# A change to a kernel

A Trainium2 kernel in Tile. Each change is traced through the code before it is run; then its result is given, and at the end why.

## The inputs

From the reference program:

~~~python
kernel_name = 'mk_gps_d2_gnn_r16_9b443a'
~~~

The reference program's inputs, by name, type and shape:

~~~text
x: float32 [625, 1024]
src: int32 [10000]
dst: int32 [10000]
L0_gnn_rms_w: float32 [1024]
L0_gnn_W_down: float32 [1024, 256]
L0_gnn_Wl: float32 [256, 256]
L0_gnn_Wr: float32 [256, 256]
L0_gnn_att: float32 [4, 64]
L0_gnn_W_up: float32 [256, 1024]
L0_mix_W_q: float32 [1024, 1024]
L0_mix_b_q: float32 [1024]
L0_mix_W_k: float32 [1024, 1024]
L0_mix_b_k: float32 [1024]
L0_mix_W_v: float32 [1024, 1024]
L0_mix_b_v: float32 [1024]
L0_mix_W_o: float32 [1024, 1024]
L0_mix_b_o: float32 [1024]
L0_ffn_w_gate: float32 [256, 1024]
L0_ffn_w_up: float32 [256, 1024]
L0_ffn_w_down: float32 [1024, 256]
L1_gnn_W_self0: float32 [1024, 1024]
L1_gnn_W_neigh0: float32 [1024, 1024]
L1_gnn_b0: float32 [1024]
L1_gnn_W_self1: float32 [1024, 1024]
L1_gnn_W_neigh1: float32 [1024, 1024]
L1_gnn_b1: float32 [1024]
L1_mix_Wq: float32 [1024, 1024]
L1_mix_bq: float32 [1024]
L1_mix_Wk: float32 [1024, 1024]
L1_mix_bk: float32 [1024]
L1_mix_Wv: float32 [1024, 1024]
L1_mix_bv: float32 [1024]
L1_mix_Wo: float32 [1024, 1024]
L1_mix_bo: float32 [1024]
L1_ffn_g1: float32 [1024]
L1_ffn_g2: float32 [1024]
L1_ffn_Wq: float32 [1024, 1024]
L1_ffn_Wkc: float32 [256, 1024]
L1_ffn_Wvc: float32 [256, 1024]
L1_ffn_Wo: float32 [1024, 1024]
L1_ffn_Wr: float32 [8, 1024]
L1_ffn_expert_bias: float32 [8]
L1_ffn_sW1: float32 [1024, 1024]
L1_ffn_sW2: float32 [1024, 1024]
L1_ffn_sW3: float32 [1024, 1024]
L1_ffn_eW1: float32 [8, 1024, 1024]
L1_ffn_eW2: float32 [8, 1024, 1024]
L1_ffn_eW3: float32 [8, 1024, 1024]
~~~

## The kernel

This version passes the check below. Parts that the changes do not touch are left out, as marked.

~~~python
from contextlib import ExitStack
import concourse.bass as bass
import concourse.tile as tile
from concourse import mybir
from concourse.masks import make_identity
from concourse._compat import with_exitstack
FP = mybir.dt.float32
BF = mybir.dt.bfloat16
HF = mybir.dt.float16
FR = mybir.dt.float32r
I32 = mybir.dt.int32
AF = mybir.ActivationFunctionType
ALU = mybir.AluOpType
AX = mybir.AxisListType
PSUM = bass.MemoryType.PSUM
DRAM = bass.MemoryType.DRAM
N = 625
NT = 5
P = 125
NP = 626
HN = 313
E = 10000
ET = E // P
EN = -(-E // 128)
EF = E // 128
ER = E - EF * 128
# ... lines 27 to 34 stand in the diff
LEAST, MOST = 1.0e-22, 1.0e16
MAGIC = 12582912.0
BIG = 1.5 * 2.0**35
def gps_kernel(tc: tile.TileContext, w: dict, out: bass.AP):
    again = attempt(tc, w, out, False)
    with tc.If(again > 0):
        attempt(tc, w, out, True)
@with_exitstack
def attempt(ctx: ExitStack, tc: tile.TileContext, w: dict, out: bass.AP, shifted: bool):
    nc = tc.nc
    const = ctx.enter_context(tc.tile_pool(name="const", bufs=1))
    dram = ctx.enter_context(tc.tile_pool(name="dram", bufs=1, space=DRAM))
    psums = []
    def ps1(name):
        pool, n = psums[-1]
        return pool.tile([128, 512], FP, tag="ps1", name=name, bufs=n)
    def ps2(name):
        return psums[-1][0].tile([128, 2, 512], FP, tag="ps2", name=name, bufs=3)
    ident = const.tile([128, 128], FP, name="ident")
    make_identity(nc, ident)
# ... lines 55 to 66 left out
    def test(col, src, n, pool):
        p, f = src.shape
        lo = pool.tile([128, n], FP, tag="lo", name="lo", bufs=1)[0:p, 0:f]
        hi = pool.tile([128, n], FP, tag="hi", name="hi", bufs=1)[0:p, 0:f]
        nc.vector.tensor_scalar(lo, src, LEAST, None, op0=ALU.is_ge)
        nc.vector.tensor_scalar(hi, src, MOST, None, op0=ALU.is_le)
        nc.vector.tensor_tensor(lo, lo, hi, op=ALU.mult)
        nc.vector.tensor_reduce(inside[0:p, col:col + 1], lo, AX.X, ALU.min)
    turn = [0]
    def copy(dst, src):
        turn[0] ^= 1
        if turn[0]:
            nc.vector.tensor_copy(dst, src)
        else:
            nc.scalar.activation(dst, src, AF.Copy)
    def rows(pool, src, lo, n, tag, bufs=2):
        t = pool.tile([128, n], FP, tag=tag, name=tag, bufs=bufs)
        nc.sync.dma_start(out=t, in_=src[:, lo:lo + n].to_broadcast([128, n]))
        return t
    class Half:
        def __init__(self, pool, src, c, tag="w", padded=None, now=True):
            v = src.rearrange("(k p) n -> p k n", p=128)
            self.parts = []
            def load():
                i = len(self.parts)
                t = pool.tile([128, 4, 512], FP, tag=tag, name="w", padded_shape=padded)
                self.parts.append(t)
                return nc.sync.dma_start(out=t, in_=v[:, 4 * i:4 * i + 4, c * 512:(c + 1) * 512])
            self.load = lambda: behind(load(), latest["pe"])
            if now:
                load()
                load()
        def __call__(self, k, lo=0, n=512):
            return self.parts[k // 4][:, k % 4, lo:lo + n]
    def group(dst, pairs):
        for i, (lhsT, rhs) in enumerate(pairs):
            made = nc.tensor.matmul(dst, lhsT=lhsT, rhs=rhs, start=(i == 0), stop=(i == len(pairs) - 1))
        latest["pe"] = made.ins.name
    class Quarter:
        def __init__(self, lo, *parts, n=256):
            self.tiles = {}
            self.n = n
            self.source = {name: [(src, k, lo + 512 * (name[1] == "2")) for src, k in parts[int(name[0]) - 1]]
                           for name in ("11", "12", "21", "22")}
        def room(self, name):
            self.tiles[name] = wpool.tile([128, 2048 // self.n, self.n], FP, tag="w",
                                          name="wq" + name)
        def load(self, *names):
            for name in names:
                self.room(name)
                at = 0
                for src, k, lo in self.source[name]:
                    n = k.stop - k.start
                    nc.sync.dma_start(out=self.tiles[name][:, at:at + n, :],
                                      in_=w[src].rearrange("(k p) n -> p k n", p=128)[:, k, lo:lo + self.n])
                    at += n
        def mix(self, dst, a, b, op):
            nc.vector.tensor_tensor(self.tiles[dst], self.tiles[a], self.tiles[b], op=op)
        def third(self):
            self.mix("12", "22", "12", ALU.subtract)
        def second(self):
            self.mix("2", "12", "11", ALU.add)
        def first(self):
            self.mix("11", "22", "2", ALU.subtract)
        def fourth(self):
            self.mix("21", "21", "2", ALU.subtract)
    def add(dst, a, b):
        nc.vector.tensor_tensor(dst, a, b, op=ALU.add)
    latest = {}
    def behind(ins, name):
        tc.add_manual_dep(ins.ins, name, mybir.DependencyInfo(mybir.DependencyClass.Sync,
                                                              mybir.DependencyReason.DATA), reason="pace")
        return ins
    def feat(name, pairs):
        p = ps2(name)
        for h in range(2):
            group(p[:, h, :HN], [(a, b[:, h * HN:(h + 1) * HN]) for a, b in pairs])
        return p[:, :, :HN]
    def halves(ap):
        return ap.rearrange("p (h n) -> p h n", h=2)
    def nodes(t):
        return slice(t * P, (t + 1) * P)
    def pad(T):
        nc.vector.memset(T[:, :, N:NP], 0.0)
    def transpose_in(T, t, src, finish=None):
        for h in range(2):
            p = ps1("ptr").rearrange("p (c n) -> p c n", c=4)
            for c in range(4):
                k = 4 * h + c
                nc.tensor.transpose(p[:, c, :P], src[:, k * 128:(k + 1) * 128], ident[:P, :P])
            dst = T[:, 4 * h:4 * h + 4, nodes(t)]
            if finish is None:
                copy(dst, p[:, :, :P])
            else:
                finish(dst, p[:, :, :P], h)
    def rows_dma(eng, dst, src):
        return [eng.dma_start(out=dst[lo:hi], in_=src[lo:hi]) for lo, hi in ((0, 112), (112, P))]
# ... lines 164 to 185 left out
    wpool = graph.enter_context(tc.tile_pool(name="w", bufs=6))
    big = graph.enter_context(tc.tile_pool(name="big", bufs=2))
    midp = graph.enter_context(tc.tile_pool(name="mid", bufs=4))
# ... lines 189 to 191 left out
    hand.enter_context(tc.manual_schedule(engines={
        mybir.EngineType.PE, mybir.EngineType.DVE, mybir.EngineType.Activation,
        mybir.EngineType.Pool, mybir.EngineType.SP}))
    do = Stream()
    hold = {}
    def mid(shape, name):
        return midp.tile(shape, FP, tag="mid", name=name)
    def bigT(name):
        return big.tile([128, KC, NP], FP, tag="big", name=name, padded_shape=[128, KC, 640])
    class LinearAttention:
# ... lines 202 to 208 left out
        def bias(self, src, c, tag):
            t = mix.tile([128, 512], FP, tag=tag, name=tag, bufs=1)
            self.rows_on.dma_start(out=t, in_=src[:, c * 512:(c + 1) * 512].to_broadcast([128, 512]))
            return t
        def weights(self, c):
            self.wk, self.wv = (Half(wpool, w[self.names[i]], c) for i in (1, 3))
        def biases(self, c):
            self.bk, self.bv = (self.bias(w[self.names[i]], c, tag) for i, tag in ((2, "bk_t"), (4, "bv_t")))
        def half(self, c, loaded=False, biased=False):
# ... lines 218 to 221 left out
            self.kf = mid([P, NT, 512], "kf")
            self.v = mid([P, NT, 4, 129], "v")
            nc.gpsimd.memset(self.v[:, :, :, 128:129], 1.0)
            self.kv.append(mix.tile([128, 4, 256], FP, tag="kv", name="kv", bufs=2))
        def key(self, t):
            kf, bk, wk = self.kf, self.bk, self.wk
            def pe():
                hold["pk", t] = ps2("pk")[:, 0, :] if self.large else ps1("pk")
                group(hold["pk", t][:P], [(self.xnT[:, k, nodes(t)], wk(k)) for k in range(KC)])
# ... lines 231 to 242 left out
        def value(self, t):
            v, bv, wv = self.v, self.bv, self.wv
            def pe():
                hold["pv", t] = ps2("pv")[:, 0, :] if self.large else ps1("pv")
                group(hold["pv", t][:P], [(self.xnT[:, k, nodes(t)], wv(k)) for k in range(KC)])
# ... lines 248 to 253 left out
        def states(self):
            kf, v, kv = self.kf, self.v, self.kv[-1]
            raw = mix.tile([128, 4, 129], FP, tag="raw", name="raw", bufs=1)
            def state(a):
                def pe():
                    hold["pkv", a] = ps1("pkv")
                    group(hold["pkv", a][:, :129], [(kf[:, t, a * 128:(a + 1) * 128], v[:, t, a, :])
# ... lines 261 to 263 left out
                def after2():
                    mask = blockmask.unsqueeze(1).to_broadcast([128, 4, 128])
                    nc.vector.tensor_tensor(kv[:, :, 0:128], raw[:, :, 0:128], mask, op=ALU.mult)
                    nc.vector.tensor_tensor(kv[:, :, 128:256], raw[:, :, 128:129].to_broadcast([128, 4, 128]), mask,
# ... lines 268 to 300 left out
    with ExitStack() as st0:
# ... lines 302 to 306 left out
        with ExitStack() as edges:
            pool = edges.enter_context(tc.tile_pool(name="l0e", bufs=1))
            psA = edges.enter_context(ExitStack())
            psums.append((psA.enter_context(tc.tile_pool(name="psA", bufs=1, space=PSUM)), 3))
            xin = big.tile([P, NT, D], FP, tag="big", name="xin")
# ... lines 312 to 332 left out
            nc.gpsimd.iota(places, pattern=[[1, NP]], base=0, channel_multiplier=0,
                           allow_small_or_imprecise_dtypes=True)
# ... lines 335 to 347 left out
            at = pool.tile([128, EN], I32, name="at")
# ... lines 349 to 364 left out
            part = dict(done=0, held=0)
# ... lines 366 to 374 left out
            def count():
                if part["held"] or part["done"] == EN:
                    return False
                lo, hi, t = counting[part["done"]]
# ... lines 379 to 384 left out
                def pe():
                    od, os = hold["hot"]
                    if t == lo:
                        part["pc"] = psums[-1][0].tile([128, NT, 512], FP, tag="pct", name="pct", bufs=1)
                    for j in range(NT):
                        made = nc.tensor.matmul(part["pc"][:P, j, :HN], lhsT=os[:, nodes(j)],
# ... lines 391 to 484 left out
            ring = big.tile([128, 10, 940], BF, tag="big", name="ring", padded_shape=[128, 10, 1024])
# ... lines 486 to 503 left out
            def gather(g, j, side):
                lo, n, p = groups[g]
                if j == 0 and side == 0:
                    ab[g] = [pool.tile([128, G, 256], FP, tag=k, name=k, bufs=5) for k in ("ga", "gb")]
                if j < n:
                    src, ix = ((xl_d, si), (xr_d, di))[side]
                    got = nc.gpsimd.indirect_dma_start(
                        out=ab[g][side][0:p, j, :], out_offset=None, in_=src[:, :],
                        in_offset=bass.IndirectOffsetOnAxis(ap=ix[0:p, lo + j:lo + j + 1], axis=0))
                    if j == 0 and side == 0 and "pe" in latest:
                        behind(got, latest["pe"])
            def score_group(g):
                lo, n, p = groups[g]
# ... lines 517 to 521 left out
            def scatter(last):
                if chunks and chunks[0][0] <= min(last, beat["raised"] - 1):
                    g, j = chunks.pop(0)
                    lo, n, p = groups[g]
# ... lines 526 to 562 left out
            def raise_all(last):
                while beat["raised"] <= min(last, beat["scored"] - 1):
                    lo, n, p = groups[beat["raised"]]
# ... lines 566 to 625 left out
            def mixed(t, ks=range(KC), keep=None, then=None, paced=True, cs=(0, 1)):
                for c in cs:
                    def pe(c=c):
                        if c == 0 and ks[0] == 0:
                            hold["px", t] = ps2("px1")
                        for k in ks:
                            made = nc.tensor.matmul(hold["px", t][:P, c, :], lhsT=oT[:, k, nodes(t)], rhs=wo[c](k),
# ... lines 633 to 689 left out
            made = [gu[:, :, 0:256], gu[:, :, 256:512], dn]
# ... lines 691 to 959 left out
    sage = mixed_up.enter_context(tc.tile_pool(name="sage", bufs=1, reuse_waits="tile"))
# ... lines 961 to 964 left out
    def degrees():
# ... lines 966 to 968 left out
        if not shifted:
            most = sage.tile([128, 1], FP, name="most")
# ... lines 971 to 974 left out
            nc.vector.tensor_tensor(inside[:, 1:2], inside[:, 1:2], most, op=ALU.mult)
    def inverses():
        def on_partitions():
            own = mix.tile([P, NP], FP, tag="qe", name="own", bufs=1)[:, 0:N].rearrange("p (t n) -> p t n", t=NT)
            nc.vector.tensor_tensor(own, dinv[:P, 0:N].rearrange("p (t n) -> p t n", t=NT),
                                    ident[:P, :P].unsqueeze(1).to_broadcast([P, NT, P]), op=ALU.mult)
            nc.vector.tensor_reduce(dinvT, own, AX.X, ALU.add)
        return [lambda: nc.vector.reciprocal(dinv, dinv), on_partitions]
    def split(src, high, low):
        nc.scalar.activation(high, src, AF.Copy)
        if not shifted:
            nc.vector.tensor_tensor(low, src, high.bitcast(FP), op=ALU.subtract)
# ... lines 987 to 994 left out
    xnh = [[midp.tile([P, NT, 512], NUM, tag="mid", name="xnh") for i in range(2)]]
    def rows_of(c, t):
# ... lines 997 to 1000 left out
        nc.vector.tensor_scalar(xh, x[:, t, c * 512:(c + 1) * 512], mv1[:, t, 0:1],
                                rs1[:, t:t + 1], op0=ALU.subtract, op1=ALU.mult)
# ... lines 1003 to 1013 left out
    xnh.append([midp.tile([P, NT, 512], NUM, tag="mid", name="xnh"), sage.tile([P, NT, 512], NUM, name="xnl")])
# ... lines 1015 to 1020 left out
    every = slice(0, KC)
    front, back = slice(0, 4), slice(4, KC)
    quarters = [Quarter(256 * i, [(a, every)], [(b, every)]) for a, b in (("W_self0", "W_neigh0"), ("W_self1", "L1_Wo"))
                for i in range(2)] + [Quarter(0, [("W_neigh1", front)], [("W_neigh1", back)], n=512)]
    def seven_products(i, p1, p2, p6, p7, p4, p5, p3, between={}):
        now, then = quarters[i], quarters[i + 1] if i + 1 < len(quarters) else None
        def other(name):
# ... lines 1028 to 1034 left out
        other(1)
        p2()
        now.first()
        other(2)
        p6()
        now.fourth()
        other(6)
# ... lines 1042 to 1044 left out
        other(7)
# ... lines 1046 to 1048 left out
        other(4)
# ... lines 1050 to 1054 left out
        other(5)
# ... lines 1056 to 1060 left out
    for k in range(KC):
# ... lines 1062 to 1067 left out
        if k % 4 == 0:
            meanT.append(mid([128, 4, NP], "meanT"))
        def pe():
            p = hold["pa"] = ps2("pa")
            for h in range(2):
                group(p[:, h, 0:HN + 1], [(xp[:, s, k % 4 * 128:k % 4 * 128 + 128],
                                           CTr[:, s, h * (HN - 1):h * (HN - 1) + HN + 1])
                                          for xp in xnh[k // 4][:1 if shifted else 2] for s in range(NT)])
        def after(k=k):
            m = meanT[k // 4][:, k % 4, :]
            for h in range(2):
                nc.vector.tensor_tensor(m[:, h * HN:(h + 1) * HN], hold["pa"][:, h, h:h + HN],
                                        dinv[:, h * HN:(h + 1) * HN], op=ALU.mult)
# ... lines 1081 to 1085 left out
    hT = [mid([128, 4, NP], "hT") for i in range(2)]
    b_t = [spool.tile([128, D], FP, name=f"b_t{i}") for i in range(2)]
    for b, name in zip(b_t, ("b1", "L1_bo")):
        nc.gpsimd.dma_start(out=b, in_=w[name].to_broadcast([128, D]))
    S1, S2, S4 = (spool.tile([128, KC, HN], FP, name=f"S{i}") for i in (1, 2, 4))
    head, tail = slice(0, HN), slice(HN, NP)
    S3 = xnT1[:, :, tail]
    def four(f):
        for j in range(2):
            f(slice(4 * j, 4 * j + 4), meanT[j])
    def sum1(k, mean):
        nc.vector.tensor_tensor(S1[:, k, :], xnT1[:, k, tail], mean[:, :, tail], op=ALU.add)
    def sum2(k, mean):
        nc.vector.tensor_tensor(S2[:, k, :], S1[:, k, :], xnT1[:, k, head], op=ALU.subtract)
    def sum3(k, mean):
        nc.vector.tensor_tensor(S3[:, k, :], xnT1[:, k, head], xnT1[:, k, tail], op=ALU.subtract)
    def sum4(k, mean):
        nc.vector.tensor_tensor(S4[:, k, :], mean[:, :, head], S2[:, k, :], op=ALU.subtract)
# ... lines 1104 to 1106 left out
    def quarter(i):
        q = quarters[i]
        kept = {}
        u = spool.tile([128, 2, HN], FP, tag="u", name="u", bufs=2)
        u3 = spool.tile([128, 2, HN], FP, tag="u", name="u3", bufs=2)
        def product(name, right, after):
            def pe():
                kept[0] = ps2("pw")
                for a in range(2):
                    wt = q.tiles[name]
                    group(kept[0][:, a, :HN], [(wt[:, k, a * 128:(a + 1) * 128], right[k]) for k in range(KC)])
            return lambda: do(None, pe, lambda: after(kept[0][:, :, :HN]))
# ... lines 1119 to 1146 left out
    early, late4 = slice(0, 2 * P), slice(2 * P, 4 * P)
    S1, S2 = (mid([128, KC, 2 * P], name) for name in ("S1", "S2"))
    S3, S4 = (spool.tile([128, KC, 2 * P], FP, name=name) for name in ("S3", "S4"))
    def sub(dst, a, b):
        nc.vector.tensor_tensor(dst, a, b, op=ALU.subtract)
    def by_four(f):
        for j in range(2):
            k = slice(4 * j, 4 * j + 4)
            f(k, hT[j], oT[:, k, :])
    def on_tokens(name, left, wt, n, parts, after):
        def pe():
            p = hold[name] = ps2(name)
            for j in range(2):
                dst = p[:P, j, :] if n == 512 else p[:P, 0, 256 * j:256 * j + 256]
                group(dst, [(left(k)[:, j * P:(j + 1) * P], wt()[:, k, :]) for k in range(parts)])
# ... lines 1162 to 1165 left out
    def rows_quarter(i):
        q = quarters[2 + i]
        u, u3 = (spool.tile([P, 2, 256], FP, tag="u", name=name, bufs=2) for name in ("u", "u3"))
        def at(c, rows):
            return x[:, rows:rows + 2, c * 512 + 256 * i:c * 512 + 256 * i + 256]
        def plus(dst, *parts):
            for part in parts:
                add(dst, dst, part)
# ... lines 1174 to 1181 left out
        def p7(p):
            add(u3, p, u)
            plus(at(0, 2), u3)
        def p5(p):
            plus(at(1, 2), p, u3)
            add(u, p, u)
        return [product("11", h_(early), lambda p: nc.scalar.activation(u, p, AF.Copy)),
                product("21", o_(early), lambda p: plus(at(0, 0), p, u)),
                product("2", S_(S2), lambda p: add(u, p, u)),
                product("12", S_(S3), p7),
                product("21", o_(late4), lambda p: plus(at(0, 2), p)),
                product("11", S_(S1), p5),
                product("22", S_(S4), lambda p: plus(at(1, 0), p, u))]
# ... lines 1195 to 1202 left out
    rows_d = dram.tile([N + 1, D], FP, name="rows_d")
    y_d = dram.tile([128 * NB, D], FP, name="y_d")
    attn = ctx.enter_context(ExitStack())
    pool = attn.enter_context(tc.tile_pool(name="attn", bufs=1, reuse_waits="tile"))
    def by_gain(dst, src, which, h, n):
        g = g_t[:, which, 4 * h:4 * h + 4].unsqueeze(2).to_broadcast([128, 4, n])
        nc.vector.tensor_tensor(dst, src, g, op=ALU.mult)
    g_t = few.tile([128, 2, KC], FP, name="g_t")
    nc.gpsimd.dma_start(out=g_t[:, 0, :], in_=w["g1"])
    nc.gpsimd.dma_start(out=g_t[:, 1, :], in_=w["g2"])
    zero = pool.tile([128, 256], FP, name="zero")
# ... lines 1214 to 1222 stand in the diff
    rs2 = few.tile([P, NT], FP, name="rs2")
    r1 = few.tile([P, NT], FP, name="r1")
    r2 = few.tile([P, NT], FP, name="r2")
    def norm_rows(t):
        st = pool.tile([P, 2, 6], FP, tag="st", name="st", bufs=2)
        for h in range(2):
            nc.vector.bn_stats(st[:, h, :], x[:, t, h * 512:(h + 1) * 512])
        nc.vector.bn_aggr(mv2[:, t, :], st)
        rs, rr = rs2[:, t:t + 1], r1[:, t:t + 1]
        nc.scalar.activation(rs, mv2[:, t, 1:2], AF.Sqrt, bias=eps_ln[:P], scale=1.0)
# ... lines 1233 to 1237 left out
        xs = hold["xs", t] = pool.tile([P, D], FP, tag="xs", name="xs", bufs=2)
        nc.vector.tensor_scalar(xs, x[:, t, :], mv2[:, t, 0:1], rr, op0=ALU.subtract, op1=ALU.mult)
    def turn_rows(T, t, which):
        xs = hold.pop(("xs", t))
        do(None, lambda: transpose_in(T, t, xs, lambda dst, src, h: by_gain(dst, src, which, h, P)))
    oT4 = pool.tile([128, KC, P], FP, name="oT4")
    nc.scalar.activation(oT4, oT[:, :, nodes(4)], AF.Copy)
    z = [big.tile([P, 2, NT, 512], NUM, tag="big", name="z") for c in range(2)]
    S12, S34 = (mid([128, 2, 4, 2 * P], name) for name in ("S12", "S34"))
    S1, S2, S3, S4 = (S[:, i] for S in (S12, S34) for i in range(2))
    wn1 = quarters[4]
    def z_last(c):
        def pe():
            hold["pz"] = ps1("pz")
            group(hold["pz"][:P], [(hT[k // 4][:, k % 4, nodes(4)], wn1.tiles[f"{1 + k // 4}{1 + c}"][:, k % 4, :])
                                   for k in range(KC)])
        do(None, pe, lambda: split(hold["pz"][:P], z[c][:, 0, 4, :], z[c][:, 1, 4, :]))
    def z_products():
        u, u3 = (pool.tile([P, D], FP, tag="xs", name=name, bufs=2).rearrange("p (j n) -> p j n", j=2)
# ... lines 1257 to 1273 left out
    def of_neighbours(t):
        def pe():
            p = hold["px"] = ps2("px3")
            for c in range(2):
                group(p[:P, c, :], [(CTr[:, s, nodes(t)], z[c][:, i, s, :]) for i in range(1 if shifted else 2)
# ... lines 1279 to 1283 left out
    def last_tile(c):
        ws, wo = (Half(wpool, w[name], c) for name in ("W_self1", "L1_Wo"))
        def now():
            def pe():
                hold["pr"] = ps2("pr")[:, 0, :]
                group(hold["pr"][:P], [(hT[k // 4][:, k % 4, nodes(4)], ws(k)) for k in range(KC)]
# ... lines 1290 to 1327 left out
    kvc = mid([128, 2 * NP + NT * 256], "kvc")
    kcT = kvc[:, 0:2 * NP].rearrange("p (a n) -> p a n", a=2)
    vc = kvc[:P, 2 * NP:].rearrange("p (t e) -> p t e", t=NT)
    wkc = wpool.tile([128, KC, 256], FP, tag="w", name="wkc")
    nc.sync.dma_start(out=wkc, in_=w["Wkc"].rearrange("(k p) n -> p k n", p=128))
    wvc = wpool.tile([128, KC, 256], FP, tag="w", name="wvc")
    nc.sync.dma_start(out=wvc, in_=w["Wvc"].rearrange("(k p) n -> p k n", p=128))
    wq = [Half(wpool, w["Wq"], c) for c in range(2)]
    def value(t):
        def pe():
            hold["pv"] = ps1("pvc")
            group(hold["pv"][:P, :256], [(nxT[:, k, nodes(t)], wvc[:, k, :]) for k in range(KC)])
        do(None, pe, lambda: copy(vc[:, t, :], hold["pv"][:P, :256]))
    def in_halves(name, pairs, dst):
        def piece(h):
            def pe():
                if h == 0:
                    hold[name] = ps2(name)
                group(hold[name][:, h, :HN], [(a, b[:, h * HN:(h + 1) * HN]) for a, b in pairs])
            do(None, pe, (lambda: copy(halves(dst), hold[name][:, :, :HN])) if h else None)
        return piece
    def query(head, a):
        dst = qT[head % 2][:, a, :]
# ... lines 1351 to 1353 left out
    for i in range(2):
        qT.append(mid([128, 2, NP], "qT"))
# ... lines 1356 to 1376 left out
    def shifted_attention():
        pT = big.tile([128, NT, D], FP, tag="big", name="pT")[:P, :, 0:NP]
        nc.gpsimd.memset(pT[:, :, N:NP], 0.0)
        def score(head, t):
            q = qT[head % 2]
            def pe():
                psc = hold["psc", t] = ps2("psc")
                for h in range(2):
                    group(psc[:P, h, :HN], [(q[:, a, nodes(t)], kcT[:, a, h * HN:(h + 1) * HN]) for a in range(2)])
            def after():
                psc = hold.pop(("psc", t))[:P, :, :HN]
# ... lines 1388 to 1394 left out
            def after2():
                pr, den = hold["pr", t]
                nc.vector.tensor_tensor(den, den, pr[:, N:NP], op=ALU.subtract)
# ... lines 1398 to 1400 left out
        def turn_scores(t):
            def pe():
                pr, _ = hold.pop(("pr", t))
                pp = hold["pp"] = [ps1("ppT").rearrange("p (c n) -> p c n", c=4) for i in range(2)]
                for s in range(NT):
                    nc.tensor.transpose(pp[s // 4][:P, s % 4, :P], pr[:, nodes(s)], ident[:P, :P])
# ... lines 1407 to 1411 left out
        def attend(head, a):
            def pe():
                hold["po", a] = feat("po", [(vc[:, s, a * 128:(a + 1) * 128], pT[:, s, :]) for s in range(NT)])
            do(None, pe, lambda: copy(halves(aT[:, 2 * head + a, :]), hold["po", a]))
        for head in range(4):
# ... lines 1417 to 1420 left out
                attend(head - 1, 0)
                attend(head - 1, 1)
            turn_scores(0)
            score(head, 2)
            turn_scores(1)
            score(head, 3)
            ahead[0](0)
            ahead[0](1)
            turn_scores(2)
            score(head, 4)
            turn_scores(3)
            ahead[1](0)
            ahead[1](1)
            turn_scores(4)
        attend(3, 0)
        attend(3, 1)
    def attention():
        ring = big.tile([128, 8, 640], FP, tag="big", name="ring")
        recs = pool.tile([128, NP], FP, tag="pr", name="recs", bufs=3)
        nc.gpsimd.memset(recs, 1.0)
        def pT(head, s):
            return ring[:P, (NT * head + s) % 8, 0:NP]
        def score(head, s):
            q = qT[head % 2]
            def pe():
                psc = hold["psc", s] = ps2("psc")
                for h in range(2):
                    group(psc[:P, h, :HN], [(kcT[:, a, nodes(s)], q[:, a, h * HN:(h + 1) * HN]) for a in range(2)])
            def after():
                p = pT(head, s)
                nc.vector.tensor_scalar(halves(p), hold.pop(("psc", s))[:P, :, :HN], 16.0 * LIMIT, None, op0=ALU.min)
                nc.scalar.activation(p, p, AF.Exp, scale=1.0 / 16.0)
            def after2():
                if s == 1:
                    hold["den", head] = pool.tile([P, NP], FP, tag="xs", name="den", bufs=2, padded_shape=[P, D])
# ... lines 1456 to 1473 left out
        for head in range(4):
            ahead = [query(head + 1, a) for a in range(2)] if head < 3 else [lambda h: None] * 2
            score(head, 0)
            if head:
                denominators(head - 1)
            score(head, 1)
            if head:
                attend(head - 1, 0)
            score(head, 2)
            if head:
                attend(head - 1, 1)
            score(head, 3)
            ahead[0](0)
            ahead[0](1)
            score(head, 4)
            ahead[1](0)
            ahead[1](1)
        do()
        attend(3, 0)
        denominators(3)
        attend(3, 1)
        for a in range(2):
            divide(3, a)
        c = pool.tile([128, NP], FP, tag="pr", name="c", bufs=3)
        nc.vector.tensor_scalar(c, recs, 1.0 / MOST, 1.0 / LEAST, op0=ALU.max, op1=ALU.min)
        nc.vector.tensor_tensor(c, c, recs, op=ALU.is_equal)
        nc.vector.tensor_reduce(inside[:, 2:3], c, AX.X, ALU.min)
    (shifted_attention if shifted else attention)()
    wo = [Half(wpool, w["Wo"], c) for c in range(2)]
    front, back = slice(0, 4), slice(4, KC)
# ... lines 1504 to 1509 left out
    wr = pool.tile([128, KC, NE], FP, name="wr")
    nc.gpsimd.dma_start(out=wr, in_=w["Wr"].rearrange("(k p) n -> p k n", p=128))
    xsum = {}
    def project(t):
        def prep():
            xs = hold["X", t] = pool.tile([128, D], FP, tag="yb", name="X", bufs=2)[:P]
            nc.vector.tensor_scalar(xs, x[:, t, :], mv2[:, t, 0:1], rs2[:, t:t + 1],
                                    op0=ALU.subtract, op1=ALU.mult)
        def pe():
            hold["pX", t] = ps2("pX2")
            for c in range(2):
                group(hold["pX", t][:P, c, :], [(aT[:, k, nodes(t)], wo[c](k)) for k in range(KC)])
        def after():
# ... lines 1523 to 1525 left out
            xs = hold["xs", t] = pool.tile([128, D], FP, tag="xg", name="xs", bufs=2)[:P]
            rr = r2[:, t:t + 1]
            nc.scalar.activation(xs, X, AF.Square, accum_out=rr)
            nc.scalar.activation(rr, rr, AF.Sqrt, bias=eps_6[:P], scale=1.0 / D)
# ... lines 1530 to 1541 left out
    S12, S34 = (mid([128, 2, 4, HN], name) for name in ("S12", "S34"))
    S1, S2, S3, S4 = (S[:, i] for S in (S12, S34) for i in range(2))
    def eighth(i):
        q = quarters[i]
        uu = mid([128, 4, 2, HN], "uu")
        kept = {}
        def product(name, right, after):
            def of(j):
                def pe():
                    kept[j] = ps2("ph13")
                    for a in range(2):
                        group(kept[j][:, a, :HN], [(q.tiles[name][:, 4 * j + k, a * 128:(a + 1) * 128], right[:, k, :])
                                                   for k in range(4)])
                do(None, pe, lambda: after(j, kept[j][:, :, :HN], uu[:, j], uu[:, 2 + j]))
            def both():
                of(0)
                of(1)
            return both
        def done(j, c, h, a, b):
            dst = hT[:, 4 * c + 2 * i:4 * c + 2 * i + 2, h]
            got = pool.tile([128, 2, HN], FP, tag="su", name="got", bufs=2)
            if j == 0:
                add(dst, a, b)
                nc.scalar.activation(got, dst, AF.Sigmoid)
                kept["gate"] = got
            else:
                add(got, a, b)
                for part in (kept["gate"], got):
                    nc.vector.tensor_tensor(dst, dst, part, op=ALU.mult)
# ... lines 1571 to 1587 left out
    nc.vector.tensor_tensor(S2, S1, tT[:, front, head], op=ALU.subtract)
# ... lines 1589 to 1593 left out
    nc.vector.tensor_tensor(S3, tT[:, front, head], tT[:, front, tail], op=ALU.subtract)
    eb_t = pool.tile([P, NE], FP, name="eb_t")
    nc.gpsimd.dma_start(out=eb_t, in_=w["expert_bias"].to_broadcast([P, NE]))
    lg = pool.tile([P, NT, NE], FP, name="lg")
    lgT = pool.tile([NE, NP], FP, name="lgT")
    def logits():
        hold["plT"] = ps2("plgT")
        for h in range(2):
            group(hold["plT"][:NE, h, :HN], [(wr[:, k, :], tT[:, k, h * HN:(h + 1) * HN]) for k in range(KC)])
    def turn_logits():
        pl = hold["pl"] = ps1("plg")
        for t in range(NT):
            nc.tensor.transpose(pl[:P, t * NE:(t + 1) * NE], lgT[:, nodes(t)], ident[:NE, :NE])
    num = pool.tile([P, NT, NE], FP, name="num")
    nc.gpsimd.iota(num, pattern=[[0, NT], [1, NE]], base=-99, channel_multiplier=0,
                   allow_small_or_imprecise_dtypes=True)
    before = pool.tile([P, P], FP, name="before")
# ... lines 1611 to 1619 stand in the diff
    token = pool.tile([P, 2, NT], HF, name="token")
    nc.gpsimd.iota(token, pattern=[[0, 2], [P, NT]], base=-N, channel_multiplier=1,
                   allow_small_or_imprecise_dtypes=True)
    place = pool.tile([128, 2, NT], I32, name="place")
    nc.gpsimd.memset(place, 0)
    do(None, logits, lambda: nc.vector.tensor_copy(halves(lgT), hold["plT"][:NE, :, :HN]))
    p6_()
    now.fourth()
    then.load("11")
    do(None, turn_logits)
    nc.vector.tensor_tensor(lg, hold["pl"][:P, 0:NT * NE].rearrange("p (t e) -> p t e", t=NT),
                            eb_t.unsqueeze(1).to_broadcast([P, NT, NE]), op=ALU.add)
    def wide(v):
        return v.unsqueeze(2).to_broadcast([P, NT, NE])
# ... lines 1634 to 1637 left out
    nc.vector.tensor_tensor(lg, lg, wide(m0), op=ALU.subtract)
# ... lines 1639 to 1643 left out
    for i in range(2):
        m = small(f"best{i}")
        nc.vector.tensor_reduce(m, lg, AX.X, ALU.max)
        hot = pool.tile([P, NT, NE], FP, name=f"hot{i}")
# ... lines 1648 to 1657 left out
    nc.vector.tensor_tensor(e2, best[1], best[0], op=ALU.subtract)
# ... lines 1659 to 1662 left out
    both = pool.tile([P, NT, NE], FP, name="both")
    nc.vector.tensor_tensor(both, hots[0], hots[1], op=ALU.add)
    flat = both.rearrange("p t e -> p (t e)")
    nc.vector.tensor_tensor(S4, tT[:, back, head], S2, op=ALU.subtract)
    p7_()
    then.load("22")
    def ranks():
        hold["prt"] = ps1("prt")
        group(hold["prt"][:P, 0:NT * NE], [(before, flat)])
        group(hold["prt"][:P, NT * NE:2 * NT * NE], [(ones[:P, :P], flat)])
        group(hold["prt"][:P, 2 * NT * NE:2 * NT * NE + 4], [(ones[:, :P], inside)])
    do(None, ranks)
    ptot = hold["prt"][:, NT * NE:2 * NT * NE]
    rank = pool.tile([P, NT + 1, NE], FP, name="rank")
    nc.vector.tensor_copy(rank[:, 0:NT, :], hold["prt"][:P, 0:NT * NE].rearrange("p (t e) -> p t e", t=NT))
    upto = pool.tile([P, NT + 1, NE], FP, name="upto")
    nc.vector.memset(upto[:, 0, :], 0.0)
    for t in range(NT):
        nc.vector.tensor_tensor(upto[:, t + 1, :], upto[:, t, :], ptot[:P, t * NE:(t + 1) * NE], op=ALU.add)
# ... lines 1682 to 1699 stand in the diff
        nc.vector.tensor_reduce(place_f[:, i, :], hots[i], AX.X, ALU.add)
    nc.vector.tensor_copy(place[:P], place_f)
    at = pool.tile([P, 2, 2 * NT], I32, name="at")
    flat = place[:P].rearrange("p i t -> p (i t)")
    nc.vector.tensor_scalar(at[:, 0, :], flat, 127, None, op0=ALU.bitwise_and)
    nc.vector.tensor_scalar(at[:, 1, :], flat, 7, None, op0=ALU.arith_shift_right)
    at_h = pool.tile([P, 2, 2 * NT], HF, name="at_h")
    nc.vector.tensor_copy(at_h, at)
    in_slot = pool.tile([P, 2 * NT, 128], HF, tag="xg", name="in_slot", bufs=2,
                        padded_shape=[P, 2 * NT + 6, 128])
    nc.vector.tensor_tensor(in_slot, count_up.unsqueeze(1).to_broadcast([P, 2 * NT, 128]),
                            at_h[:, 0, :].unsqueeze(2).to_broadcast([P, 2 * NT, 128]), op=ALU.is_equal)
    in_blk = pool.tile([P, 2 * NT, NB], HF, name="in_blk")
    nc.vector.tensor_tensor(in_blk, count_up[:, 0:NB].unsqueeze(1).to_broadcast([P, 2 * NT, NB]),
                            at_h[:, 1, :].unsqueeze(2).to_broadcast([P, 2 * NT, NB]), op=ALU.is_equal)
# ... lines 1715 to 1729 stand in the diff
        hold["psl"] = ps1("psl")
        group(hold["psl"][:, 0:NB], [(in_slot[:, i, :], in_blk[:, i, :]) for i in range(2 * NT)])
    do(None, tokens, lambda: nc.vector.tensor_scalar(slots, hold["psl"][:, 0:NB], float(N), None, op0=ALU.add))
    p5_()
    then.third()
    p3_()
    then.room("2")
    p1_, p2_, p6_, p7_, p4_, p5_, p3_ = eighth(1)
    p1_()
    then.second()
    p2_()
    then.first()
    p6_()
    then.fourth()
    p7_()
    p4_()
    p5_()
# ... lines 1747 to 1766 stand in the diff
            pu = ps2("pu")
            group(pu[:, 0, :], [(xgT[:, k, :], w1(k)) for k in range(KC)])
            group(pu[:, 1, :], [(xgT[:, k, :], w3(k)) for k in range(KC)])
            su = pool.tile([128, 512], FP, tag="su", name="su", bufs=2, padded_shape=[128, 2 * HN])
            nc.scalar.activation(su, pu[:, 0, :], AF.Sigmoid)
            nc.vector.tensor_tensor(su, pu[:, 0, :], su, op=ALU.mult)
            nc.vector.tensor_tensor(su, pu[:, 1, :], su, op=ALU.mult)
            p = ps1("phb").rearrange("p (c n) -> p c n", c=4)
            for a in range(4):
                nc.tensor.transpose(p[:, a, :], su[:, a * 128:(a + 1) * 128], ident)
            copy(hb[:, 4 * c:4 * c + 4, :], p)
        yb = pool.tile([128, D], FP, tag="yb", name="yb", bufs=2)
        py = ps2("pyb")
        for c in range(2):
            w2 = Half(midp, W2, c, tag="mid", padded=[128, 4, 645])
# ... lines 1782 to 1807 stand in the diff
            pair = []
            for i, (tag, n) in enumerate((("xg", 2), ("yb", 2))):
                yg = pool.tile([128, D], FP, tag=tag, name="yg", bufs=n)
                nc.gpsimd.indirect_dma_start(out=yg, out_offset=None, in_=y_d[:, :],
                                             in_offset=bass.IndirectOffsetOnAxis(ap=place[:, i, t:t + 1], axis=0))
                pair.append(yg)
            return pair
        def shared(t):
            for c in range(2):
                pp = ps1("py")
                group(pp[:P], [(hT[:, k, nodes(t)], sw2[k // 5][:, k % 5, c * 512:(c + 1) * 512])
# ... lines 1819 to 1836 left out
    return again
# ... lines 1838 to 1895 left out
def kernel(**inputs):
# ... lines 1897 to 1901 left out
    for name, a in _layout({k: np.asarray(v) for k, v in inputs.items()}).items():
        a = np.ascontiguousarray(a)
        arrays[f"in_{name}_dram"] = a
        args[name] = nc.dram_tensor(f"in_{name}_dram", a.shape, mybir.dt.from_np(a.dtype),
                                    kind="ExternalInput").ap()
    out = nc.dram_tensor("out_0_dram", (N, D), FP, kind="ExternalOutput").ap()
# ... lines 1908 to 1911 left out
~~~

## The check

Each version is built for the chip and then run in the instruction-level simulator with its race detector on. The run must end, and the outputs must be finite and agree with the reference within bounds. A version can fail by a data race, a semaphore race, a deadlock, NaN or inf, wrong values, a read of memory that it has not written, or a refusal by the build. The simulator fills memory that was never written with NaN and refuses most reads of bytes that still belong to an earlier tile. Tile gives a tile its slot at its first write; tiles of one tag take their slots in the order in which the code first writes them, while other ready work may be reordered; a deadlock over slots is found when the kernel is built. The race detector takes semaphore waits and drains, with what follows from them, as order. Queue order serves between TensorE's matmuls and transposes, except in the row-tile case below; on another engine it does not order a compute instruction's write after an earlier compute instruction's read, whatever the distance. It also counts as data races, when nothing orders them, two engines on one PSUM bank and 32-partition quadrant, reads included; two matmuls from different row tiles of one tiling mode into one bank and quadrant; and two Pool instructions in which different Q7 cores both read or both write the same 16 partitions, the cores being counted from each operand's start partition. A wait on an engine's compute instruction covers its earlier compute instructions. Most reads of SBUF or PSUM bytes last written under another tensor's name are refused, padding included.

## Change 1, to the kernel above

~~~diff
--- before.py
+++ after.py
@@ -27,8 +27,10 @@
 D = 1024
 KC = D // 128
 NE = 8
-NB = 17
-NB_MIN = 10
+NS = 20
+NW = 8
+NB = NS + 2 * NW
+WIDE = 192
 FAR = -1.0e30
 LIMIT = 60.0
 LINEAR = 20.0
@@ -1214,9 +1216,6 @@
     nc.gpsimd.memset(zero, 0.0)
     for k in range(4):
         nc.gpsimd.dma_start(out=rows_d[N:N + 1, k * 256:(k + 1) * 256], in_=zero[0:1, :])
-    for b in range(NB_MIN, NB):
-        nc.gpsimd.dma_start(out=y_d[b * 128:(b + 1) * 128, :].rearrange("p (a n) -> p a n", a=4),
-                            in_=zero.unsqueeze(1).to_broadcast([128, 4, 256]))
     nxT = pool.tile([128, KC, NP], FP, name="nxT")
     nc.gpsimd.memset(nxT[:, :, N:NP], 0.0)
     mv2 = few.tile([P, NT, 2], FP, name="mv2")
@@ -1611,9 +1610,11 @@
     nc.gpsimd.memset(before, 1.0)
     nc.gpsimd.affine_select(out=before, in_=before, pattern=[[1, P]], compare_op=ALU.is_gt, fill=0.0,
                             base=0, channel_multiplier=-1)
-    blk = pool.tile([P, NB, NE], FP, name="blk")
-    nc.gpsimd.iota(blk, pattern=[[1, NB], [0, NE]], base=0, channel_multiplier=0,
-                   allow_small_or_imprecise_dtypes=True)
+    blk = pool.tile([P, NS + NW, NE], FP, name="blk")
+    jobs = (slice(0, NS), slice(NS, NS + NW))
+    for job in jobs:
+        nc.gpsimd.iota(blk[:, job, :], pattern=[[1, job.stop - job.start], [0, NE]], base=0, channel_multiplier=0,
+                       allow_small_or_imprecise_dtypes=True)
     count_up = pool.tile([P, 128], HF, name="count_up")
     nc.gpsimd.iota(count_up, pattern=[[1, 128]], base=0, channel_multiplier=0,
                    allow_small_or_imprecise_dtypes=True)
@@ -1682,18 +1683,44 @@
     nblk = pool.tile([P, NE], I32, name="nblk")
     nc.vector.tensor_scalar(nblk, upto[:, NT, :], 127.0, None, op0=ALU.add)
     nc.vector.tensor_scalar(nblk, nblk, 7, None, op0=ALU.arith_shift_right)
-    ends = [pool.tile([P, NE], FP, name=f"ends{i}") for i in range(4)]
-    nc.vector.tensor_copy(ends[0], nblk)
-    first_blk = pool.tile([P, NE], FP, name="first_blk")
+    blocks = pool.tile([P, NE], FP, name="blocks")
+    nc.vector.tensor_copy(blocks, nblk)
+    ends = [pool.tile([P, 2, NE], FP, name=f"ends{i}") for i in range(4)]
+    single, wide_ = ends[0][:, 0, :], ends[0][:, 1, :]
+    nc.vector.scalar_tensor_tensor(wide_, blocks, -128.0, upto[:, NT, :], op0=ALU.mult, op1=ALU.add)
+    nc.vector.tensor_scalar(wide_, wide_, float(WIDE - 256), None, op0=ALU.is_le)
+    nc.vector.scalar_tensor_tensor(wide_, blocks, 2.0, wide_, op0=ALU.is_ge, op1=ALU.mult)
+    nc.vector.scalar_tensor_tensor(single, wide_, -2.0, blocks, op0=ALU.mult, op1=ALU.add)
     for i in range(3):
         d = 1 << i
-        nc.vector.tensor_copy(ends[i + 1][:, 0:d], ends[i][:, 0:d])
-        nc.vector.tensor_tensor(ends[i + 1][:, d:NE], ends[i][:, d:NE], ends[i][:, 0:NE - d], op=ALU.add)
+        nc.vector.tensor_copy(ends[i + 1][:, :, 0:d], ends[i][:, :, 0:d])
+        nc.vector.tensor_tensor(ends[i + 1][:, :, d:NE], ends[i][:, :, d:NE], ends[i][:, :, 0:NE - d], op=ALU.add)
+    first_blk = pool.tile([P, 2, NE], FP, name="first_blk")
     nc.vector.tensor_tensor(first_blk, ends[3], ends[0], op=ALU.subtract)
-    nc.vector.tensor_scalar(first_blk, first_blk, 128.0, None, op0=ALU.mult)
+    meta = pool.tile([P, NS + NW + 4], I32, name="meta")
+    counts = meta[:, NS + NW:NS + NW + 4]
+    nc.vector.tensor_copy(counts[:, 0:2], ends[3][:, :, NE - 1])
+    nc.vector.tensor_scalar(counts[:, 2:3], counts[:, 0:1], 2, None, op0=ALU.arith_shift_right)
+    nc.vector.tensor_scalar(counts[:, 0:1], counts[:, 0:1], 3, None, op0=ALU.bitwise_and)
+    shift = pool.tile([P, 1], FP, name="shift")
+    nc.vector.tensor_scalar(shift, counts[:, 0:1], -1.0, 4.0, op0=ALU.mult, op1=ALU.add)
+    nc.vector.tensor_scalar(first_blk[:, 0, :], first_blk[:, 0, :], shift, None, op0=ALU.add)
+    nc.vector.tensor_scalar(ends[3][:, 0, :], ends[3][:, 0, :], shift, None, op0=ALU.add)
+    other = pool.tile([P, NE], FP, name="other")
+    nc.vector.tensor_scalar(other, first_blk[:, 1, :], 2.0, float(NS + 2), op0=ALU.mult, op1=ALU.add)
+    nc.vector.tensor_tensor(other, other, blocks, op=ALU.subtract)
+    nc.vector.tensor_tensor(other, other, first_blk[:, 0, :], op=ALU.subtract)
+    for v in (other, single, first_blk[:, 0, :]):
+        nc.vector.tensor_scalar(v, v, 128.0, None, op0=ALU.mult)
+    def per_expert(v):
+        return v.unsqueeze(1).to_broadcast([P, NT, NE])
     rank = rank[:, 0:NT, :]
     nc.vector.tensor_tensor(rank, rank, upto[:, 0:NT, :], op=ALU.add)
-    nc.vector.tensor_tensor(rank, rank, first_blk.unsqueeze(1).to_broadcast([P, NT, NE]), op=ALU.add)
+    in_wide = pool.tile([P, NT, NE], FP, name="in_wide")
+    nc.vector.tensor_tensor(in_wide, rank, per_expert(single), op=ALU.is_ge)
+    nc.vector.tensor_tensor(in_wide, in_wide, per_expert(other), op=ALU.mult)
+    nc.vector.tensor_tensor(rank, rank, per_expert(first_blk[:, 0, :]), op=ALU.add)
+    nc.vector.tensor_tensor(rank, rank, in_wide, op=ALU.add)
     place_f = pool.tile([P, 2, NT], FP, name="place_f")
     for i in range(2):
         nc.vector.tensor_tensor(hots[i], hots[i], rank, op=ALU.mult)
@@ -1715,15 +1742,15 @@
     nc.vector.tensor_tensor(in_blk, in_blk, token.rearrange("p i t -> p (i t)").unsqueeze(2)
                             .to_broadcast([P, 2 * NT, NB]), op=ALU.mult)
     slots = pool.tile([128, NB], I32, name="slots")
-    nc.vector.tensor_tensor(blk, blk, ends[3].unsqueeze(1).to_broadcast([P, NB, NE]), op=ALU.is_ge)
-    exp_f = pool.tile([P, NB], FP, name="exp_f")
+    for i, job in enumerate(jobs):
+        nc.vector.tensor_tensor(blk[:, job, :], blk[:, job, :],
+                                ends[3][:, i:i + 1, :].to_broadcast([P, job.stop - job.start, NE]), op=ALU.is_ge)
+    exp_f = pool.tile([P, NS + NW], FP, name="exp_f")
     nc.vector.tensor_reduce(exp_f, blk, AX.X, ALU.add)
-    meta = pool.tile([P, NB + 2], I32, name="meta")
     within = pool.tile([P, 1], FP, name="within")
     nc.vector.tensor_reduce(within, hold["prt"][:P, 2 * NT * NE:2 * NT * NE + 4], AX.X, ALU.add)
-    nc.vector.tensor_scalar(meta[:, NB + 1:NB + 2], within, -1.0, 512.0, op0=ALU.mult, op1=ALU.add)
-    nc.vector.tensor_scalar(meta[:, 0:NB], exp_f, float(NE - 1), None, op0=ALU.min)
-    nc.vector.tensor_copy(meta[:, NB:NB + 1], ends[3][:, NE - 1:NE])
+    nc.vector.tensor_scalar(counts[:, 3:4], within, -1.0, 512.0, op0=ALU.mult, op1=ALU.add)
+    nc.vector.tensor_scalar(meta[:, 0:NS + NW], exp_f, float(NE - 1), None, op0=ALU.min)
     p4_()
     then.load("21")
     def tokens():
@@ -1747,20 +1774,28 @@
     p3_()
     do.flush()
     hand.close()
-    def block(b):
-        e = nc.values_load(meta[0:1, b:b + 1], engines=(mybir.EngineType.SP,), min_val=0, max_val=NE - 1,
+    def expert(i):
+        e = nc.values_load(meta[0:1, i:i + 1], engines=(mybir.EngineType.SP,), min_val=0, max_val=NE - 1,
                            skip_runtime_bounds_check_because="clamped to the experts' range on the chip")
-        W1, W3, W2 = (w["e" + k][bass.ds(e, 1)].rearrange("o a b -> (o a) b") for k in ("W1", "W3", "W2"))
-        xg = pool.tile([128, D], FP, tag="xg", name="xg", bufs=2)
+        return [w["e" + k][bass.ds(e, 1)].rearrange("o a b -> (o a) b") for k in ("W1", "W3", "W2")]
+    def take(b, n=128):
+        xg = pool.tile([128, D], FP, tag="xg", name="xg", bufs=2)[:n]
         nc.gpsimd.indirect_dma_start(out=xg, out_offset=None, in_=rows_d[:, :],
-                                     in_offset=bass.IndirectOffsetOnAxis(ap=slots[:, b:b + 1], axis=0))
-        xgT = pool.tile([128, KC, 128], FP, tag="xgT", name="xgT", bufs=2)
+                                     in_offset=bass.IndirectOffsetOnAxis(ap=slots[0:n, b:b + 1], axis=0))
+        return xg
+    def turned(name, xg, dst):
+        n = xg.shape[0]
         for h in range(2):
-            p = ps1("pxg").rearrange("p (c n) -> p c n", c=4)
+            p = ps1(name).rearrange("p (c n) -> p c n", c=4)[:, :, 0:n]
             for c in range(4):
                 k = 4 * h + c
-                nc.tensor.transpose(p[:, c, :], xg[:, k * 128:(k + 1) * 128], ident)
-            by_gain(xgT[:, 4 * h:4 * h + 4, :], p, 1, h, 128)
+                nc.tensor.transpose(p[:, c, :], xg[:, k * 128:(k + 1) * 128], ident[:n, :n])
+            by_gain(dst[:, 4 * h:4 * h + 4, :], p, 1, h, n)
+    def block(b):
+        W1, W3, W2 = expert(b)
+        xg = take(b)
+        xgT = pool.tile([128, KC, 128], FP, tag="xgT", name="xgT", bufs=2)
+        turned("pxg", xg, xgT)
         hb = pool.tile([128, KC, 128], FP, tag="hb", name="hb", bufs=2)
         for c in range(2):
             w1, w3 = Half(wpool, W1, c), Half(wpool, W3, c)
@@ -1782,26 +1817,75 @@
             group(py[:, c, :], [(hb[:, k, :], w2(k)) for k in range(KC)])
             copy(yb[:, c * 512:(c + 1) * 512], py[:, c, :])
         nc.scalar.dma_start(out=y_d[b * 128:(b + 1) * 128, :], in_=yb)
+    def wide_job(i):
+        W1, W3, W2 = expert(NS + i)
+        b = NS + 2 * i
+        xgT, hb, yT = (three[:, j] for j in range(3))
+        turned("pxg", take(b), xgT[:, :, 0:128])
+        turned("pxh", take(b + 1, WIDE - 128), xgT[:, :, 128:WIDE])
+        for c in range(2):
+            w1, w3 = Half(wpool, W1, c), Half(wpool, W3, c)
+            for m in (0, 2):
+                pu = ps2("puw")
+                for j, wt in enumerate((w1, w3)):
+                    for a in range(2):
+                        group(pu[:, j, a * WIDE:(a + 1) * WIDE], [(wt(k, (m + a) * 128, 128), xgT[:, k, :])
+                                                                  for k in range(KC)])
+                su = pool.tile([128, 2 * WIDE], FP, tag="su", name="su", bufs=2, padded_shape=[128, 2 * HN])
+                nc.scalar.activation(su, pu[:, 0, 0:2 * WIDE], AF.Sigmoid)
+                nc.vector.tensor_tensor(su, pu[:, 0, 0:2 * WIDE], su, op=ALU.mult)
+                nc.vector.tensor_tensor(hb[:, 4 * c + m:4 * c + m + 2, :],
+                                        pu[:, 1, 0:2 * WIDE].rearrange("p (a n) -> p a n", a=2),
+                                        su.rearrange("p (a n) -> p a n", a=2), op=ALU.mult)
+        for c in range(2):
+            w2 = Half(midp, W2, c, tag="mid", padded=[128, 4, 645])
+            for m in (0, 2):
+                p = ps1("pyT")[:, 0:2 * WIDE].rearrange("p (a n) -> p a n", a=2)
+                for a in range(2):
+                    group(p[:, a, :], [(w2(k, (m + a) * 128, 128), hb[:, k, :]) for k in range(KC)])
+                copy(yT[:, 4 * c + m:4 * c + m + 2, :], p)
+        for part, lo, n in ((b, 0, 128), (b + 1, 128, WIDE - 128)):
+            yb = pool.tile([128, D], FP, tag="yb", name="yb", bufs=2)[:n]
+            py = ps2("pyw")
+            for k in range(KC):
+                nc.tensor.transpose(py[:n, k // 4, (k % 4) * 128:(k % 4 + 1) * 128], yT[:, k, lo:lo + n], ident)
+            for c in range(2):
+                copy(yb[:, c * 512:(c + 1) * 512], py[:n, c, :])
+            nc.scalar.dma_start(out=y_d[part * 128:part * 128 + n, :], in_=yb)
+    def count_of(i, most):
+        at = NS + NW + i
+        return nc.values_load(meta[0:1, at:at + 1], min_val=0, max_val=most,
+                              skip_runtime_bounds_check_because="a count of at most 17 blocks, made on the chip")
+    def wides(i):
+        with tc.If(n_wide > i):
+            wide_job(i)
+            if i + 1 < NW:
+                wides(i + 1)
+    def odd(i):
+        with tc.If(n_odd > i):
+            block(3 - i)
+            if i < 2:
+                odd(i + 1)
+    def fours(i):
+        with tc.If(n_fours > i):
+            for b in range(4 * i + 4, 4 * i + 8):
+                block(b)
+            if 4 * i + 8 < NS:
+                fours(i + 1)
+    three = big.tile([128, 3, KC, WIDE], FP, tag="big", name="three")
+    n_wide = count_of(1, NW)
+    wides(0)
     sw2 = [big.tile([128, 5, D], FP, tag="big", name="sw2"), gpool.tile([128, 3, D], FP, tag="CT", name="sw2b")]
     sw2_v = w["sW2"].rearrange("(k p) n -> p k n", p=128)
-    def load_sw2():
-        for k in range(KC):
-            nc.sync.dma_start(out=sw2[k // 5][:, k % 5, :], in_=sw2_v[:, k, :])
-    for b in range(NB_MIN):
-        block(b)
-        if b == 1:
-            load_sw2()
-    count = nc.values_load(meta[0:1, NB:NB + 1], min_val=0, max_val=NB,
-                           skip_runtime_bounds_check_because="a sum of eight clamped counts of blocks")
-    def rest(b):
-        with tc.If(count > b):
-            block(b)
-            if b + 1 < NB:
-                rest(b + 1)
-    rest(NB_MIN)
+    for k in range(KC):
+        nc.sync.dma_start(out=sw2[k // 5][:, k % 5, :], in_=sw2_v[:, k, :])
+    n_odd = count_of(0, 3)
+    odd(0)
+    n_fours = count_of(2, 4)
+    fours(0)
     again = None
     if not shifted:
-        again = nc.values_load(meta[0:1, NB + 1:NB + 2], min_val=0, max_val=512,
+        again = nc.values_load(meta[0:1, NS + NW + 3:NS + NW + 4], min_val=0, max_val=512,
                                skip_runtime_bounds_check_because="512 less four sums of up to 128 ones and zeros")
     with tc.manual_schedule(engines={mybir.EngineType.PE, mybir.EngineType.DVE, mybir.EngineType.Pool}):
         def fetch(t):
~~~

### Trace

1. Hunks in order.
   - Constants: `NB` goes from 17 to `NS + 2 * NW` = 36; `NS` = 20, `NW` = 8, `WIDE` = 192. `y_d` grows to 4608 rows.
   - The zero fill of `y_d` blocks 10 to 16 is removed.
   - `blk` becomes [P, 28, 8] from two iotas.
   - The placement arithmetic is rewritten: `blocks`, `ends` as [P, 2, NE], `first_blk`, `meta`/`counts`, `shift`, `other`, `in_wide`.
   - The expert lookup runs per job; `counts[:, 3:4]` carries the retry flag.
   - `block` is split into `expert`, `take`, `turned`. `wide_job` is new, with `three` (tag "big"), `ps1`, `ps2`, and tags "su", "xg", "yb", "w", "mid".
   - Dispatch becomes nested Ifs: `wides`, `odd`, `fours`. The `sw2` load moves after `wides`.

2. Does the arithmetic classify correctly? `wide_` = upto - 128*blocks, then `is_le` against `WIDE - 256` = -64, then multiplied by (blocks >= 2).
   - n = 156: blocks 2, 156 - 256 = -100, so wide = 1 and single = 0.
   - n = 200: 200 - 256 = -56, so wide = 0 and single = 2.
   - n = 300: blocks 3, -84, so wide = 1 and single = 1; ranks 128 to 299 are 172 rows, within 192.
   - n = 0: blocks 0, so both are zero.

   The last two blocks of a wide expert hold at most 192 rows, as `WIDE` requires.

3. Can singles overrun `NS`? There are 1250 assignments over 8 experts, so ceilings sum to at most 17. With 17 singles, `counts[0]` = 17 & 3 = 1, `counts[2]` = 4, `shift` = 3, and blocks run 3 to 19. With 4 singles, the remainder is 0, `shift` = 4, blocks 4 to 7. With 3 singles, `shift` = 1, blocks 1 to 3. `odd` runs 3, then 2, then 1; `fours` runs 4-7, 8-11, 12-15, 16-19 and stops at `4 * i + 8 < NS`. Every occupied block is run. The shift to `counts[2]` precedes the in-place `& 3`, so it reads the whole total.

4. Are wide destinations right? A token in a wide expert needs (NS + 2*first_w)*128 + rank - single*128. The code adds `first_blk[:, 0, :]` to the rank, then `other` = 2*first_w + NS + 2 - blocks - first_s, times 128. With single = blocks - 2 these agree. `other` is formed after `first_blk[:, 0, :]` receives `shift`, and that same shifted value is later added, so it cancels. `in_wide` compares `rank` before `first_blk` is added, which is right. A non-wide expert's own ranks stay below single*128; other experts' values are finite and are masked by `hots[i]`. Highest place is block 35, exact in half precision, and `count_up[:, 0:NB]` covers it.

5. Expert lookup: block b counts the ends at or below b. Single ends include `shift`, wide ends do not, and both iotas start at 0. Job `NS + i` therefore names the i-th wide expert. Empty experts have equal consecutive ends and are skipped. `meta[:, 0:28]` and the four `counts` columns are all written before any `values_load`; the new flag index `NS + NW + 3` matches `counts[:, 3:4]`.

6. Operand legality. `shift` is a [P, 1] fp32 tile used as a pointer scalar. VectorE takes such a scalar. Bit operations are on I32 columns with immediates, the form already used for `at`. The strided [P, 2] view `ends[3][:, :, NE - 1]` steps along the free dimension only.

7. `wide_job` shapes. `take(b + 1, 64)` yields 64 partitions with 64 indices. Transposing [64, 128] with `ident[:64, :64]` gives [128, 64], and `by_gain` with n = 64 fits. `xgT` columns 0:128 and 128:192 are written for all eight k before the groups read them. `pu[:, j, a * WIDE:...]` covers 384 of 512 columns, one bank per j. Does the second group's start lose the first one? The Trainium skill's PSUM page says the first matmul of a group clears bits, not data; group a = 0 has finished all eight matmuls, so its sums stay. Outputs use disjoint columns.

8. Second half: `hb` chunk 4c + m + a is hidden row block 512c + 128(m + a), matching `w2(k, ...)` over k. `yT` holds output columns by 192 tokens. The transpose back puts [n, 128] at bank k // 4, column (k % 4)*128, with full `ident` for 128 input partitions. Rows go to `y_d[part * 128:part * 128 + n]`, the places computed in step 4. Could row tiles collide? The 64-row transposes start at partition 0 only, so there is one row tile, and TensorE order holds.

9. Slots. `three` is 3*8*192*4 = 18432 bytes, below the tag's 20480-byte slot. It is last read in the innermost `wides`; `sw2`, also "big", is first written after. Even with one of the two slots held to the end by `hT` (its allocation is left out), `three` then `sw2` can share the other in code order. "w" holds four tiles of six, "mid" two of four. `su` is 384 of its padded 626. Growth in the `exp` pool is `blk` 352 bytes, `in_blk` 380, and small tiles, somewhat above 1 KiB; the total cannot be formed from the printed lines.

10. Is the removed zero fill missed? `fetch` gathers `y_d[:, :]` by `place`. Block 0, unused jobs and rows 64-127 of each wide second block are never written. The places of steps 3 and 4 point only at written rows: single blocks are stored whole, wide second halves hold ranks below 64. Unfilled slots select row N = 625 of `rows_d`, which is still zeroed. By index, no unwritten byte is fetched. Whether a checker looks at the whole source of a gather cannot be read here; this remains the main uncertainty.

11. Conditionals: depths are 8, 3 and 4, against 7 before. Three counts stay in registers with the retry flag. The stores to `y_d` inside the Ifs and the later gathers name one DRAM tile, so the dependency is tracked. The added VectorE chain stands in program order, each producer before its reader.

12. Weighing: no certain fault appears in placement, shapes, banks or slots. The riskiest access is the gather from a partly unwritten `y_d`, closed by the ranges in `fours`, `odd` and `wide_job` matching `place`. Space and a whole-source check are the residual risks, so a pass is forecast.

Verdict before the run: it passes the check (chance of passing: 72 in 100).

### Result

The version produced NaN or inf.

~~~text
NonfiniteError: y_d_5009 has 3072 nan elements, 2.34375% of the runs that the gather moves
~~~

## Trying a fix

The gather into `yg` moves 128 rows of D = 1024, 131072 elements; 3072 are three rows, 2.34375 %. `place` is made by `nc.gpsimd.memset(place, 0)` over 128 partitions, and `nc.vector.tensor_copy(place[:P], place_f)` fills only P = 125. Partitions 125 to 127 keep index 0, yet `ap=place[:, i, t:t + 1]` hands all 128 over. They fetch row 0 of `y_d`. Block 0 used to run always; with `shift` and `block(3 - i)` numbering starts at 1 or later, so row 0 is never stored. Step 10 weighed only the tokens' places. The repair gives the padding index a written row. No block is stored in every run, so row 0, which no store touches, takes zeros; the readers of `yg` are left out, and its shape stays. `slots` is written on all 128 partitions, so `take` lacks this slip.

~~~diff
--- before.py
+++ after.py
@@ -1217,4 +1217,5 @@
     for k in range(4):
         nc.gpsimd.dma_start(out=rows_d[N:N + 1, k * 256:(k + 1) * 256], in_=zero[0:1, :])
+        nc.gpsimd.dma_start(out=y_d[0:1, k * 256:(k + 1) * 256], in_=zero[0:1, :])
     nxT = pool.tile([128, KC, NP], FP, name="nxT")
     nc.gpsimd.memset(nxT[:, :, N:NP], 0.0)
~~~

Four writes of 256 columns cover row 0 in each attempt, so the three padding partitions fetch zeros in both gathers of every `t`, while the 125 token rows keep their computed places. No tile or on-chip space is added, and Tile orders the later gathers after these writes. What remains is a fault that the NaN hid: a race around the conditional stores, or wrong values from a wide job. The count of exactly three rows speaks against other unwritten rows in that gather. Chance of passing: 88 in 100.

The patched version passed the check.

The pass confirms that zeros in row 0 of `y_d` remove the unwritten read; the patched version was not run on a chip. It does not show what the left-out readers of `yg` do with partitions 125 to 127. The patch cures the fault in both attempts and gives up no part of the change, for four small writes more. Gathering only `P` rows, with `yg` and `place` cut alike, may be another repair; it was not run, and it rests on the left-out readers of `yg`.

## Why change 1 failed

The rule comes from the check: memory never written holds NaN; and the gather here reads a row for every index it is handed, padding included. Before the change `for b in range(NB_MIN): block(b)` stored block 0 in every run, so the default index met written bytes.

On a chip (not run) the three rows would bring stale DRAM bytes into partitions 125 to 127. Tiles hold 125 nodes, so the output is likely unharmed; the lines that consume `yg` are left out.

The trace in hindsight. Step 10 went wrong. It saw that block 0 is never written, then closed with "The places of steps 3 and 4 point only at written rows" and "By index, no unwritten byte is fetched". It assumed that every index in `place` comes from the placement arithmetic. Setting the 128 partitions of the gather against the P = 125 that `nc.vector.tensor_copy(place[:P], place_f)` fills would have given three default indices into the very block that the step named.

Step 10 also put the doubt on a check of the whole source. The message counts the runs that the gather moves, so that worry was misplaced. Step 12 repeats the false closure: the ranges in `fours`, `odd` and `wide_job` match `place[:P]` only. Steps 2 to 4 on the arithmetic itself are not contradicted by the runs.

To carry over. When a change stops writing some rows of a gathered DRAM tensor, check the index of every partition that the gather uses, padding partitions with a default index included, against the rows still written.
